# A change to a kernel

A Trainium2 kernel in raw Bass. Each change is traced through the code before it is run; then its result is given, and at the end why.

## The inputs

The reference program's inputs, by name, type and shape:

~~~text
x: float32 [4, 256, 128]
ctx_1024: float32 [4, 256, 128]
L0_attn_Wq: float32 [128, 128]
L0_attn_Wk: float32 [128, 128]
L0_attn_Wv: float32 [128, 128]
L0_attn_Wo: float32 [128, 128]
L0_xattn_W_kv: float32 [128, 256]
L0_xattn_W_q: float32 [128, 128]
L0_xattn_W_proj: float32 [128, 128]
L0_xattn_b_proj: float32 [128]
L0_ffn_gate_w: float32 [128, 8]
L0_ffn_w1: float32 [8, 128, 512]
L0_ffn_b1: float32 [8, 512]
L0_ffn_w2: float32 [8, 512, 128]
L0_ffn_b2: float32 [8, 128]
~~~

## The kernel

This version passes the check below. Parts that the changes do not touch are left out, as marked.

~~~python
from contextlib import ExitStack
import concourse.bass as bass
from concourse import mybir
ALU = mybir.AluOpType
ACT = mybir.ActivationFunctionType
AX_X = mybir.AxisListType.X
F32 = mybir.dt.float32
BF16 = mybir.dt.bfloat16
U32 = mybir.dt.uint32
NB, S, D = 4, 256, 128
P = 128
NT = S // P
NH, HD = 16, 8
NG, GH = 4, 4
NE, TOPK, FF = 8, 2, 512
NC = FF // P
NPART = 3
BLOCK = NPART * HD
ROWS = NPART * BLOCK
NFILL = NPART * NPART
MAXROW = ROWS
VW = 32
VC = HD + 1
NPAIR = NG // 2
SCALE = float(HD) ** -0.5
EPS = 1e-5
NHID = 4
NA = 3
UP_EARLY = 8
WARM = 16
MASKED = -2.0 ** 100
LARGEST = 2.0 ** 126
FFN_STEPS = ((-11, "u0"), (-10, "u1"), (-9, "u2"), (-8, "u3"), (-4, "u4"), (-3, "u5"), (-1, "u6"), (1, "u7 g0"),
             (2, "d0 g1 g2"), (3, "d1 d2 g3"), (4, "d3 g4 g5"), (5, "d4 s0 g6 g7"), (7, "u8 d5"), (8, "d6 u9 d7 d8"),
             (9, "s1 u10 d9 u11 d10 d11 s2"), (10, "u12 u13 d12 u14 d13 u15 d14 d15 s3"))
LAG = 11
NJOB = 2 * NB
GRP_UNITS = (3, 4)
def plan():
    extra, row_of = {}, {}
    def put(half, *step):
        extra.setdefault(half, []).append(step)
    start = [("keep_warm", 0, 0), ("ln_stats", 0, 0), ("constants", 0, 0), ("ln_apply", 0, 0), ("ln_turn", 0, 0),
             ("ln_stats", 0, 1), ("constants", 0, 1), ("ln_apply", 0, 1), ("qk_self", 0, 0), ("ln_turn", 0, 1),
             ("ctx_turn", 1, 0), ("ctx_turn", 1, 1), ("qk_cast", 0, 0), ("ln_stats", 0, 2), ("qk_self", 0, 1),
             ("ln_apply", 0, 2), ("ln_stats", 0, 3), ("stack_fill", 0, 0)]
    start += [("q_select", 0, 0, g, u) for g in range(2) for u in range(2)]
    start += [("ln_turn", 0, 2)]
    start += [("q_select", 0, 0, g, u) for g in range(2, NG) for u in range(2)]
    start += [("stack_put", 0, 1), ("stack_fill", 0, 1)]
    put(1, "v_self", 0, 0)
    put(2, "qk_self", 0, 2)
    put(2, "stack_get", 0, 1)
    put(3, "rope", 0, 2)
    put(3, "k_cross", 1, 0)
    put(4, "ln_apply", 0, 3)
# ... lines 57 to 70 left out
    put(9, "ctx_turn", 1, 3)
    put(10, "v_cross", 1, 2)
    put(12, "k_cross", 1, 3)
    put(13, "v_cross", 1, 3)
    put(13, "stack_write", 0, 3, 1)
    put(14, "stack_write", 0, 3, 0)
    put(16, "stack_read", 0, 3, 1)
    put(16, "stack_read", 0, 3, 0)
    for b in range(NB):
        put(16 + 3 * b, "k_split", 1, b)
        put(17 + 3 * b, "stack_write_k", 1, b)
    for b in range(1, NB):
        put(8 * b + 1, "v_self", 0, b)
# ... lines 84 to 104 left out
    last = 2 * NG * NJOB + LAG
    for half, names in FFN_STEPS:
# ... lines 107 to 115 left out
    for half in range(last + 24):
        units = []
        for kind, m in (("scores_max", half), ("scores_exp", half - LAG)):
# ... lines 119 to 122 left out
        if half in row_of:
            order.append(("max_rows", *row_of[half]))
        order += [step for _, step in sorted(units, key=lambda unit: unit[0])]
        if half in row_of:
# ... lines 127 to 133 left out
    count, total, steps = [0, 0], 0, []
# ... lines 135 to 143 left out
        st = dict(kind=kind, s=s, b=b, g=g[0] if g else 0, u=g[1] if len(g) > 1 else 0, misc=misc, unit=0,
                  norm=norms.get(kind, 0))
# ... lines 146 to 154 left out
def heads_of(g):
    k, j = divmod(g, 2)
    return [k * 2 * GH + 2 * i + j for i in range(GH)]
def unit_of(s, g, u):
    heads = heads_of(g)
    if s == 0 and u == 0:
        return heads, 0
    if s == 0:
        return heads[2 * (u - 1):2 * u], 1
    return heads[2 * (u % 2):2 * (u % 2) + 2], u // 2
def a_units_until(job):
    return sum(NG * GRP_UNITS[j // NB] for j in range(job + 1))
def b_units_until(group):
    return sum(GRP_UNITS[n // (NG * NB)] for n in range(group + 1))
def build(nc, x, ctx_in, w_self, w_cross, b_proj, rope, gate_w, w1_biases, w2, out):
    steps, a_total, b_total = plan()
    use = {(st["kind"], st["s"], st["b"]): st["misc"] for st in steps if st["misc"]}
    scratch = nc.dram_tensor("scratch", [2, NB, 2, NPART, P, S], BF16).ap()
    with ExitStack() as ctx:
        def sb(name, shape, dt=F32):
            return ctx.enter_context(nc.sbuf_tensor(name, shape, dt))
        def sem(name):
            return ctx.enter_context(nc.semaphore(name))
        def sems(name, n=NB):
            return [sem(f"{name}{i}") for i in range(n)]
        res = sb("res", [P, NB, NT, D])
# ... lines 181 to 184 left out
        gate_sb = sb("gate_sb", [P, NE])
        rope_sb = sb("rope_sb", [P, 2, S])
        bproj = sb("bproj", [P, D])
        ident = sb("ident", [P, P])
        ident16 = sb("ident16", [P, P], BF16)
        mask16 = sb("mask16", [P, GH, P], BF16)
        row_mask = sb("row_mask", [P, S])
        masked = sb("masked", [P, 2, 2 * S], BF16)
        mask16T = sb("mask16T", [P, GH, P], BF16)
        ones = sb("ones", [P, P])
        neg_half = sb("neg_half", [P, NT])
        euler = sb("euler", [P, NE])
        stats = sb("stats", [P, NB, NT, 6])
        mv = sb("mv", [P, NB, NT, 2])
        rstd = sb("rstd", [P, NB, NT])
# ... lines 200 to 202 left out
        rot = sb("rot", [P, 2, 2, 2, S])
        kc = sb("kc", [P, NB, S])
        hid = sb("hid", [P, NHID, NC, S])
        parts = hid[:, 0:3].rearrange("p n c t -> p (n c t)").bitcast(BF16).rearrange(
            "p (b w i t) -> p b w i t", b=NB, w=2, i=NPART)
        parts_ctx = sb("parts_ctx", [P, NB, NPART, S], BF16)
        stackQ = sb("stackQ", [MAXROW + 2, NB, NH, S], BF16)
        stackK = sb("stackK", [MAXROW + 2, NB, NH, S], BF16)
        ones16 = sb("ones16", [P, S], BF16)
        V = sb("V", [P, 2, NB, NT, NH // 2, 3 * VC])
        def values_in(s, b):
            both = V[:, s, b].rearrange("p t m c -> p (t m) c")
            whole = both[:, :, 0:HD]
            return bass.AP(whole.tensor, whole.offset, [whole.ap[0], whole.ap[1], [2 * VC, 2], [1, HD]])
        negmax = sb("negmax", [P, NB, NH, NT])
        maxT = sb("maxT", [NT * NH, NB, 2, P], BF16)
        E = sb("E", [P, 3, GH, NT, S])
# ... lines 220 to 229 left out
        NW = 6
        w1s = sb("w1s", [P, NW, FF + NC])
        w2s = sb("w2s", [P, NW, NC, D])
        psA = ctx.enter_context(nc.psum_tensor("psA", [P, NA, 512], F32))
        psB = ctx.enter_context(nc.psum_tensor("psB", [P, 2, 512], F32))
        psV = ctx.enter_context(nc.psum_tensor("psV", [P, 512], F32))
        psM = ctx.enter_context(nc.psum_tensor("psM", [P, 2, 512], F32))
        def own_q(b):
            return 0 if b == 0 else 16
        def own_k(b):
            return 16 * NFILL if b < 2 else 16 * NPART
        def select_bank(pair):
            return (psA[:, 0], psA[:, 1], psA[:, 2], psA[:, 0], psB[:, 0], psB[:, 1], psA[:, 1], psA[:, 2])[pair]
        def up_bank(q):
            if q < UP_EARLY:
                return psA[:, q % 2]
            return (psA[:, 0], psA[:, 1], psB[:, 0], psB[:, 1])[(q - UP_EARLY) % 4]
        def sum_bank(b):
            return psA[:, 2] if b % 2 == 0 else psV
        x_in, ctx_loaded = sems("x_in"), sem("ctx_loaded")
        wQK_in, wVO_in, wC_in, rope_in = sem("wQK_in"), sem("wVO_in"), sem("wC_in"), sem("rope_in")
        gate_in, bproj_in = sem("gate_in"), sem("bproj_in")
        ident_set, row_mask_set, consts, v_init, v_zeroed = sem("ident_set"), sem("row_mask_set"), sem("consts"), sem("v_init"), sem("v_zeroed")
        ones16_set, ones_in = sem("ones16_set"), sem("ones_in")
        misc_full, misc_taken = sems("misc_full", 2), sems("misc_taken", 2)
        var_ready, rstd_ready, xn_ready = sem("var_ready"), sem("rstd_ready"), sem("xn_ready")
        parts_k_self, parts_q_self = sems("parts_k_self"), sems("parts_q_self")
        scr_k_self, scr_q_self = sems("scr_k_self"), sems("scr_q_self")
        parts_k, parts_q, scr_k = sems("parts_k"), sems("parts_q"), sems("scr_k")
        rope_first, qk_full = sem("rope_first"), sem("qk_full")
# ... lines 260 to 263 left out
        a_full, a_taken = sem("a_full"), sem("a_taken")
        b_full, b_taken = sem("b_full"), sem("b_taken")
# ... lines 266 to 275 left out
        def thrice(s, b, i, n):
            src = scratch[s, b, 0, i:i + n]
            return bass.AP(src.tensor, src.offset, [[NH * S, n * HD], [0, NPART], [1, NH * S]])
        block = ctx.enter_context(nc.Block())
        @block.sync
        def _(sp):
            for b in range(NB):
                sp.dma_start(res[:, b], x[b].rearrange("(t p) d -> p t d", p=P)).then_inc(x_in[b], 16)
                if b == 0:
                    sp.dma_start(wQK[:, :, :], w_self[:, 0:4, :]).then_inc(wQK_in, 16)
                    sp.dma_start(rope_sb[:, :, :], rope).then_inc(rope_in, 16)
            sp.dma_start(ctx_tok[:, :, :, :],
                         ctx_in.rearrange("b (t p) d -> p (b t) d", p=P)).then_inc(ctx_loaded, 16)
            sp.dma_start(wVO[:, :, :], w_self[:, 4:6, :]).then_inc(wVO_in, 16)
            sp.dma_start(wC[:, :, :], w_cross).then_inc(wC_in, 16)
            sp.dma_start(gate_sb[:, :], gate_w).then_inc(gate_in, 16)
            sp.dma_start(bproj[:, :], b_proj.partition_broadcast(P)).then_inc(bproj_in, 16)
            def write_parts(s, b, which, src, done):
                sp.dma_start(scratch[s, b, which].rearrange("i p t -> p i t"), src).then_inc(done, 16)
            def read_q(s, b):
                sp.dma_start(stackQ[0:ROWS, b], thrice(s, b, 0, NPART)).then_inc(q_in[b], 16)
            def fill_k(b, i, r, ready):
                sp.wait_ge(ready, r + 1)
                sp.dma_start(stackK[i * BLOCK + r:(i + 1) * BLOCK:NPART, b], parts[:, b, 1, r]).then_inc(k_in[b], 16)
            def fill_q(b, i, r, ready):
                sp.wait_ge(ready, i + 1)
                sp.dma_start(stackQ[i * BLOCK + r:(i + 1) * BLOCK:NPART, b], parts[:, b, 0, i]).then_inc(q_in[b], 16)
            def read_k(s, b):
                src = scratch[s, b, 1]
                by_part = bass.AP(src.tensor, src.offset, [[NH * S, HD], [P * S, NPART], [1, NH * S]])
                for i in range(NPART):
                    r = i * NPART * HD
                    sp.dma_start(stackK[r:r + NPART * HD, b], by_part).then_inc(k_in[b], 16)
            sp.wait_ge(ones16_set, 1)
            for i in range(2):
                half = ones16[i * P // 2:(i + 1) * P // 2, :]
                sp.dma_start(stackK[MAXROW + i:MAXROW + i + 1].rearrange("o b h t -> o (b h) t"),
                             half).then_inc(ones_in, 16)
            for st in steps:
                kind, s, b = st["kind"], st["s"], st["b"]
                if kind == "stack_fill" and s == 0:
                    for r in range(NPART):
                        for i in range(NPART if b > 0 or r == 0 else NPART - 1):
                            fill_k(b, i, r, parts_k_self[b])
                if kind == "stack_fill" and s == 1:
                    for i in range(NPART):
                        for r in range(NPART):
                            fill_q(b, i, r, parts_q[b])
                if kind == "stack_write":
                    which = st["g"]
                    sp.wait_ge((parts_q_self[b], parts_k_self[b])[which], NPART)
                    write_parts(s, b, which, parts[:, b, which], (scr_q_self[b], scr_k_self[b])[which])
                if kind == "stack_read":
                    which = st["g"]
                    sp.wait_ge((scr_q_self[b], scr_k_self[b])[which], 16)
# ... lines 331 to 338 left out
                    sp.wait_ge(b_full, b_units_until(NG * (b + 1) - 1))
                    sp.wait_ge(scr_k[b], 16)
                    read_k(s, b)
                if kind == "max_rows":
                    bank, k = use[("max_turn", s, b)][0]
                    sp.wait_ge(misc_taken[bank], k)
                    for i in range(2):
                        sp.dma_start(stackQ[MAXROW + i:MAXROW + i + 1, b].rearrange("o h (t q) -> o (h t) q", t=NT),
                                     maxT[:, b, i, :]).then_inc(maxrow_in[b], 16)
                if kind == "route_pick":
                    sp.wait_ge(chosen, b + 1)
                    chosen_e = [sp.value_load(top_i[0:1, b, k:k + 1], min_val=0, max_val=NE - 1) for k in range(TOPK)]
                    for k, e in enumerate(chosen_e):
# ... lines 352 to 370 left out
        def _(pool):
            own = [0]
            def then(ins):
                own[0] += 1
                ins.then_inc(pool_own, 1)
                pool.wait_ge(pool_own, own[0])
            def split(src, dst, ready):
                pool.tensor_copy(dst[:, 0], src).then_inc(ready, 1)
                pool.wait_ge(ready, 1)
                then(pool.tensor_tensor(src, src, dst[:, 0], ALU.subtract))
                pool.tensor_copy(dst[:, 1], src).then_inc(ready, 1)
                pool.wait_ge(ready, 2)
                pool.tensor_tensor(dst[:, 2], src, dst[:, 1], ALU.subtract).then_inc(ready, 1)
            def causal(m, sign):
                pool.affine_select(out=m[:, :, :], in_=m[:, :, :], compare_op=ALU.is_ge, fill=MASKED, base=0,
                                   pattern=[[0, GH], [-sign, P]], channel_multiplier=sign).then_inc(consts, 1)
            then(pool.memset(neg_half[:, :], -0.5))
            then(pool.memset(ident[:, :], 0.0))
            pool.affine_select(out=ident[:, :], in_=ident[:, :], compare_op=ALU.not_equal, fill=1.0, base=0,
                               pattern=[[-1, P]], channel_multiplier=1).then_inc(ident_set, 1)
            pool.memset(ones16[:, :], 1.0).then_inc(ones16_set, 1)
            v_pairs = V[:, :, :, :, :, :].rearrange("p w b t m c -> p (w b t m) c")
            pool.memset(v_pairs[:, :, HD:VC], 1.0).then_inc(v_init, 1)
            pool.memset(v_pairs[:, :, 3 * VC - 1:3 * VC], 1.0).then_inc(v_init, 1)
            pool.memset(ones[:, :], 1.0).then_inc(consts, 1)
            pool.memset(euler[:, :], 2.718281828459045).then_inc(consts, 1)
            pool.memset(ident16[:, :], 0.0)
            then(pool.memset(row_mask[:, :], 0.0))
            then(pool.memset(mask16[:, :, :], 0.0))
            def rsqrt_var(n, b):
                pool.wait_ge(var_ready, n + 1)
                then(pool.tensor_scalar(rstd[:, b, :], mv[:, b, :, 1], EPS, None, ALU.add))
                pool.tensor_tensor(rstd[:, b, :], rstd[:, b, :], neg_half[:, :], ALU.pow).then_inc(rstd_ready, 1)
                pool.wait_ge(rstd_ready, n + 1)
            for st in steps:
                kind, s, b, g, misc = st["kind"], st["s"], st["b"], st["g"], st["misc"]
                if kind == "ln_stats":
                    rsqrt_var(st["norm"], b)
                if kind == "constants" and b == 0:
                    pool.affine_select(out=ident16[:, :], in_=ident16[:, :], compare_op=ALU.not_equal, fill=1.0, base=0,
                                       pattern=[[-1, P]], channel_multiplier=1).then_inc(consts, 1)
                    pool.wait_ge(one_hot_zeroed, 1)
                    pool.wait_ge(consts, 3)
                    middle = one_hot[:, :, 2 * BLOCK:3 * BLOCK].rearrange("p h (d r) -> p h d r", r=NPART)
                    by_head = ident16[:, :].rearrange("p (d h o) -> p h d o", h=NH, o=1)
                    pool.tensor_copy(middle, by_head.to_broadcast([P, NH, HD, NPART])).then_inc(one_hot_set, 1)
                    causal(mask16, 1)
                    pool.wait_ge(consts, 4)
                    pool.tensor_copy(row_mask[:, P:S], mask16[:, 0, :]).then_inc(row_mask_set, 1)
                if kind == "constants" and b == 1:
                    pool.memset(v_pairs[:, :, VC:2 * VC], 0.0).then_inc(v_init, 1)
                    then(pool.memset(mask16T[:, :, :], 0.0))
                    causal(mask16T, -1)
                if kind == "rope" or (kind == "qk_self" and b == 1):
                    pool.wait_ge(rope_first, b + 1)
                    both = ((1, parts_k_self[b]), (0, parts_q_self[b]))
                    for w, ready in both if b > 1 else both[::-1]:
                        cs, sn = rot[:, b % 2, 0, w], rot[:, b % 2, 1, w]
                        then(pool.tensor_tensor(cs, cs, sn, ALU.add))
                        split(cs, parts[:, b, w], ready)
                if kind == "q_cross":
# ... lines 432 to 437 left out
                    pool.tensor_tensor(res[:, b], res[:, b],
                                       bproj[:, :].rearrange("p (o d) -> p o d", o=1).to_broadcast([P, NT, D]),
                                       ALU.add).then_inc(bias_added, 1)
                if kind == "k_split":
                    for bank, k in use[("k_cross", s, b)]:
# ... lines 443 to 458 left out
        def _(dve):
            own = [0]
            def then(ins):
                own[0] += 1
                ins.then_inc(dve_own, 1)
                dve.wait_ge(dve_own, own[0])
            def split(src, dst, ready):
                dve.tensor_copy(dst[:, 0], src).then_inc(ready, 1)
                dve.wait_ge(ready, 1)
                then(dve.tensor_tensor(src, src, dst[:, 0], ALU.subtract))
                dve.tensor_copy(dst[:, 1], src).then_inc(ready, 1)
                dve.wait_ge(ready, 2)
                dve.tensor_tensor(dst[:, 2], src, dst[:, 1], ALU.subtract).then_inc(ready, 1)
            def rope_terms(banks, out, sem_done):
                as_is, turned = (banks[:, n].rearrange("p (w t) -> p w t", w=2) for n in range(2))
                dve.tensor_tensor(out[:, 0], as_is, rope_sb[:, 0:1, :].to_broadcast([P, 2, S]), ALU.mult)
                dve.tensor_tensor(out[:, 1], turned, rope_sb[:, 1:2, :].to_broadcast([P, 2, S]),
                                  ALU.mult).then_inc(sem_done, 1)
            dve.memset(psV[:, :], 0.0).then_inc(v_zeroed, 1)
            dve.memset(one_hot[:, :, :], 0.0).then_inc(one_hot_zeroed, 1)
            for st in steps:
# ... lines 480 to 491 left out
                if kind == "ln_apply":
                    dve.wait_ge(rstd_ready, st["norm"] + 1)
                    for t in range(NT):
                        last = dve.tensor_scalar(xn[:, b, t, :], res[:, b, t, :], mv[:, b, t, 0:1], rstd[:, b, t:t + 1],
                                                 ALU.subtract, ALU.mult)
                    last.then_inc(xn_ready, 1)
                if kind == "rope" or (kind == "qk_self" and b < 2):
                    if b == 0:
                        dve.wait_ge(rope_in, 16)
                    dve.wait_ge(qk_full, b + 1)
                    if b >= 2:
                        dve.wait_ge(parts_q_self[b - 2], NPART)
                    rope_terms(psB, rot[:, b % 2], rope_first)
                    if b < 2:
                        dve.wait_ge(rope_first, b + 1)
                        if b == 0:
                            both = ((1, parts_k_self[b]), (0, parts_q_self[b]))
                            for w, ready in both:
                                dve.tensor_tensor(rot[:, b, 0, w], rot[:, b, 0, w], rot[:, b, 1, w],
                                                  ALU.add).then_inc(first_sum, 1)
                            for n, (w, ready) in enumerate(both):
                                dve.wait_ge(first_sum, n + 1)
# ... lines 514 to 522 left out
                if kind == "scores_max":
                    u, bank = st["u"], unit % NA
                    dve.wait_ge(a_full, unit + 1)
                    heads, t = unit_of(s, g, u)
                    nh = len(heads)
                    scores = psA[:, bank].rearrange("p (h k) -> p h k", h=nh)
                    if s == 0:
                        keys = (t + 1) * P
                        if unit == 0:
                            dve.wait_ge(row_mask_set, 1)
                        if unit >= 2:
                            dve.wait_ge(a_taken, unit - 1)
                        for i, h in enumerate(heads):
                            last = dve.tensor_tensor_reduce(out=masked[:, unit % 2, i * keys:(i + 1) * keys], in0=scores[:, i, 0:keys],
                                                            in1=row_mask[:, S - keys:S], scale=-1.0, scalar=LARGEST,
                                                            op0=ALU.add, op1=ALU.min,
                                                            accum_out=negmax[:, b, h, t:t + 1])
                        last.then_inc(a_taken, 1)
                        continue
                    dve.tensor_reduce(negmax[:, b, heads[0]:heads[-1] + 1:2, t], scores, AX_X, ALU.max, negate=True).then_inc(a_taken, 1)
                if kind == "max_rows":
                    bank, k = use[("max_turn", s, b)][0]
                    dve.wait_ge(misc_full[bank], k)
                    if s == 1:
                        dve.wait_ge(maxrow_in[b], 32)
                    m = psM[0:NT * NH, bank, 0:P]
# ... lines 549 to 561 left out
                if kind == "o_proj":
# ... lines 563 to 566 left out
                    y = psM[:, bank, 0:S].rearrange("p (t d) -> p t d", t=NT)
                    dve.tensor_tensor(res[:, b], res[:, b], y, ALU.add).then_inc(misc_taken[bank], 1)
                    dve.wait_ge(misc_taken[bank], k)
                if kind == "route_mean":
# ... lines 571 to 602 left out
                if kind == "moe_out":
                    dve.wait_ge(down_done, 2 * TOPK * (b + 1))
                    dve.wait_ge(bias2_added, b + 1)
                    dve.tensor_tensor(res[:, b], res[:, b], sum_bank(b)[:, 0:S].rearrange("p (t d) -> p t d", t=NT),
                                      ALU.add).then_inc(y_taken, 1)
        @block.scalar
        def _(act):
            for st in steps:
                kind, s, b, g, misc, unit = st["kind"], st["s"], st["b"], st["g"], st["misc"], st["unit"]
                job = s * NB + b
                if kind == "ln_turn":
                    bank, k = misc[0]
                    act.wait_ge(misc_full[bank], k)
                    if s < 2:
                        act.activation(xnT[:, b, :], psM[:, bank, 0:S], ACT.Copy).then_inc(misc_taken[bank], 1)
                    else:
                        act.activation(xnT[:, b, :], psM[:, bank, 0:S], ACT.Copy,
                                       accum_out=seqsum[:, b, 0:1]).then_inc(misc_taken[bank], 1)
                if kind == "qk_cast":
                    for n, done in enumerate((first_sum, first_rest)):
                        for m, (w, ready) in enumerate(((1, parts_k_self[b]), (0, parts_q_self[b]))):
                            act.wait_ge(done, m + 1)
                            act.activation(parts[:, b, w, n], rot[:, b, 0, w], ACT.Copy).then_inc(ready, 1)
                if kind == "stack_fill" and s == 0 and b == 0:
                    for r in range(1, NPART):
                        act.wait_ge(parts_k_self[b], r + 1)
                        act.dma_start(stackK[2 * BLOCK + r:ROWS:NPART, b], parts[:, b, 1, r]).then_inc(k_in[b], 16)
                if kind == "q_select":
                    pair = 2 * g + st["u"]
                    h = heads_of(g)[2 * st["u"]]
                    act.wait_ge(q_selected, pair + 1)
                    act.activation(stackQ[0:ROWS, b, h:h + 3:2, :],
                                   select_bank(pair)[0:ROWS].rearrange("p (h t) -> p h t", h=2), ACT.Copy).then_inc(q_copied, 1)
                if kind == "stack_put":
                    act.wait_ge(parts_q_self[b], NPART)
                    act.dma_start(scratch[0, b, 0].rearrange("i p t -> p i t"),
                                  parts[:, b, 0]).then_inc(scr_q_self[b], 16)
                if kind == "stack_get":
                    act.wait_ge(scr_q_self[b], 16)
                    act.dma_start(stackQ[0:ROWS, b], thrice(s, b, 0, NPART)).then_inc(q_in[b], 16)
                if kind == "ctx_turn":
                    bank, k = misc[0]
                    act.wait_ge(misc_full[bank], k)
                    act.activation(ctxT[:, b, :], psM[:, bank, 0:S], ACT.Copy).then_inc(misc_taken[bank], 1)
                if kind in ("v_self", "v_cross"):
                    bank, k = misc[0]
                    act.wait_ge(misc_full[bank], k)
                    act.activation(values_in(s, b),
                                   psM[:, bank, 0:S].rearrange("p (m j d) -> p m j d", j=2, d=HD),
                                   ACT.Copy).then_inc(misc_taken[bank], 1)
                if kind == "k_cross":
                    bank, k = misc[0]
                    act.wait_ge(misc_full[bank], k)
                    act.activation(kc[:, b], psM[:, bank, 0:S], ACT.Copy).then_inc(misc_taken[bank], 1)
                if kind == "q_cross":
                    bank, k = misc[0]
                    act.wait_ge(misc_full[bank], k)
                    act.wait_ge(parts_q_self[2 + b] if b < 2 else parts_q[b - 2], NPART)
                    act.activation(rot[:, b % 2, 0, 0], psM[:, bank, 0:S], ACT.Copy).then_inc(misc_taken[bank], 1)
                if kind == "scores_exp":
                    grp = job * NG + g
                    u, bank = st["u"], unit % 2
                    if grp >= 3 and u == 0:
                        act.wait_ge(v_full, grp - 2)
                    act.wait_ge(b_full, unit + 1)
                    if s == 0 and u < 2:
                        dst = E[:, grp % 3, 2 * u:2 * u + 2, 0, :]
                    elif s == 0:
                        dst = E[:, grp % 3, :, 1, P:S]
                    else:
                        dst = E[:, grp % 3, 2 * (u % 2):2 * (u % 2) + 2, u // 2, :]
                    act.activation(dst, psB[:, bank].rearrange("p (h q) -> p h q", h=dst.shape[1]), ACT.Exp,
                                   scale=SCALE).then_inc(b_taken, 1)
                if kind == "values" and g % 2 == 1:
                    grp = job * NG + g
                    act.wait_ge(v_full, grp + 1)
                    if g == 1 and job >= 2:
                        for bank, k in use[("o_turn", *divmod(job - 2, NB))]:
                            act.wait_ge(misc_full[bank], k)
                    act.activation(oT[:, job % 2, g // 2, :], psV[:, 0:S], ACT.Copy).then_inc(v_taken, 1)
                if kind == "o_back":
                    bank, k = misc[0]
                    act.wait_ge(misc_full[bank], k)
                    act.activation(oNT[:, job % 2, :], psM[:, bank, 0:S], ACT.Copy).then_inc(misc_taken[bank], 1)
                if kind in ("moe_up", "moe_gelu"):
                    n = b * TOPK + s
# ... lines 689 to 703 left out
        def _(pe):
            def misc_free(bank, k):
                if k > 1:
                    pe.wait_ge(misc_taken[bank], k - 1)
            def taken(kind, s, b):
                for bank, k in use[(kind, s, b)]:
                    pe.wait_ge(misc_taken[bank], k)
            def turn(src, bank):
                for t in range(NT):
                    last = pe.transpose(psM[:, bank, t * P:(t + 1) * P], src[:, t, :], ident[:, :])
                return last
            for st in steps:
# ... lines 716 to 759 left out
                if kind == "q_cross":
                    taken("ln_turn", 1, b)
                    pe.matmul(psM[:, bank, 0:S], wC[:, 0, :], xnT[:, b, :], start=True,
                              stop=True).then_inc(misc_full[bank], 1)
                if kind == "keep_warm":
                    pe.wait_ge(ones16_set, 1)
                    for _ in range(WARM):
                        pe.matmul(psA[:, 0, 0:S], ones16[:, 0:P], ones16[:, :], start=True, stop=True)
# ... lines 768 to 783 left out
                    last.then_inc(q_selected, 1)
                if kind == "scores_max":
                    u, bank = st["u"], unit % NA
                    if g == 0 and u == 0:
                        if job > 0:
                            pe.wait_ge(q_in[b], own_q(b) + 16 * NFILL * s)
                        pe.wait_ge(k_in[b], own_k(b) + 16 * NPART * s)
                    if unit >= NA:
                        pe.wait_ge(a_taken, unit - NA + 1)
                    else:
                        pe.wait_ge(q_copied, (4, 7, 8)[unit])
                    heads, t = unit_of(s, g, u)
                    keys = (t + 1) * P if s == 0 else S
                    for i, h in enumerate(heads):
                        last = pe.matmul(psA[:, bank, i * keys:(i + 1) * keys], stackQ[0:ROWS, b, h, t * P:(t + 1) * P],
                                         stackK[0:ROWS, b, h, 0:keys], start=True, stop=True)
                    last.then_inc(a_full, 1)
                if kind == "max_turn":
                    pe.wait_ge(a_taken, a_units_until(job))
                    pe.transpose(psM[0:NT * NH, bank, 0:P], negmax[:, b], ident[:, :]).then_inc(misc_full[bank], 1)
                if kind == "scores_exp":
                    u, bank = st["u"], unit % 2
                    if g == 0 and u == 0:
                        pe.wait_ge(maxrow_in[b], 32 * (s + 1))
                    if unit >= 2:
                        pe.wait_ge(b_taken, unit - 1)
                    if s == 0:
                        heads, t, q0 = (heads_of(g)[2 * u:2 * u + 2], 0, 0) if u < 2 else (heads_of(g), 1, P)
                    else:
                        heads, t = unit_of(s, g, u)
                        q0 = 0
                    n = S - q0
                    if unit == 0:
                        pe.wait_ge(ones_in, 32)
                        pe.wait_ge(consts, 5)
                    if unit < 2:
                        pe.wait_ge(rope_first, NB)
                    for i, h in enumerate(heads):
                        last = pe.matmul(psB[:, bank, i * n:(i + 1) * n], stackK[:, b, h, t * P:(t + 1) * P],
                                         stackQ[:, b, h, q0:S], start=(s == 1 or i == 0), stop=(s == 1),
                                         skip_group_check=True)
                    if s == 0:
                        blocks = psB[:, bank].rearrange("p (h q) -> p h q", h=len(heads))[:, :, 0:P]
                        last = pe.matmul(blocks, ident16[:, :], mask16T[:, 0:len(heads), :], start=False, stop=True,
                                         skip_group_check=True)
                    last.then_inc(b_full, 1)
                if kind == "values":
                    grp = job * NG + g
                    if grp == 0:
                        pe.wait_ge(v_init, 3)
                        pe.wait_ge(v_zeroed, 1)
                    elif g % 2 == 0:
                        pe.wait_ge(v_taken, grp // 2)
                    if g == 0:
                        taken("v_self" if s == 0 else "v_cross", s, b)
                    pe.wait_ge(b_taken, b_units_until(grp))
                    j = g % 2
                    for t in range(NT):
# ... lines 842 to 848 left out
                if kind == "o_turn":
                    pe.wait_ge(v_taken, NPAIR * (job + 1))
                    for t in range(NT):
                        for i in range(NPAIR):
# ... lines 853 to 855 left out
                if kind == "o_back":
                    taken("o_turn", s, b)
                    turn(oN[:, job % 2], bank).then_inc(misc_full[bank], 1)
                if kind == "o_proj":
                    taken("o_back", s, b)
# ... lines 861 to 908 left out
def kernel(x, ctx_1024, L0_attn_Wq, L0_attn_Wk, L0_attn_Wv, L0_attn_Wo, L0_xattn_W_kv, L0_xattn_W_q,
# ... lines 910 to 936 left out
    args = [nc.dram_tensor(k, v.shape, mybir.dt.from_np(v.dtype), kind="ExternalInput").ap() for k, v in arrays.items()]
    out = nc.dram_tensor("out_dram", (NB, S, D), F32, kind="ExternalOutput").ap()
# ... lines 939 to 942 left out
~~~

## The check

Each version is built for the chip and then run in the instruction-level simulator with its race detector on. The run must end, and the outputs must be finite and agree with the reference within bounds. A version can fail by a data race, a semaphore race, a deadlock, NaN or inf, wrong values, a read of memory that it has not written, or a refusal by the build. The simulator fills memory that was never written with NaN and refuses most reads of bytes that still belong to an earlier tile. The race detector takes semaphore waits and drains, with what follows from them, as order. Queue order serves between TensorE's matmuls and transposes, except in the row-tile case below; on another engine it does not order a compute instruction's write after an earlier compute instruction's read, whatever the distance. It also counts as data races, when nothing orders them, two engines on one PSUM bank and 32-partition quadrant, reads included; two matmuls from different row tiles of one tiling mode into one bank and quadrant; and two Pool instructions in which different Q7 cores both read or both write the same 16 partitions, the cores being counted from each operand's start partition. A wait on an engine's compute instruction covers its earlier compute instructions. Most reads of SBUF or PSUM bytes last written under another tensor's name are refused, padding included.

## Change 1, to the kernel above

~~~diff
--- before.py
+++ after.py
@@ -19,6 +19,9 @@
 ROWS = NPART * BLOCK
 NFILL = NPART * NPART
 MAXROW = ROWS
+KEPT = 48
+CAUSAL = ROWS + KEPT
+STEP = 3
 VW = 32
 VC = HD + 1
 NPAIR = NG // 2
@@ -29,7 +32,10 @@
 UP_EARLY = 8
 WARM = 16
 MASKED = -2.0 ** 100
-LARGEST = 2.0 ** 126
+SHRINK = 2.0 ** -30
+KEY_TOP = 2.0 ** 73
+KEY_STEPS = ((3, 1.0), (2, 2.0 ** -73), (1, 0.0))
+QUERY_STEPS = ((3, -2.0 ** -93), (2, -2.0 ** -20), (1, -2.0 ** 53), (0, 0.0))
 FFN_STEPS = ((-11, "u0"), (-10, "u1"), (-9, "u2"), (-8, "u3"), (-4, "u4"), (-3, "u5"), (-1, "u6"), (1, "u7 g0"),
              (2, "d0 g1 g2"), (3, "d1 d2 g3"), (4, "d3 g4 g5"), (5, "d4 s0 g6 g7"), (7, "u8 d5"), (8, "d6 u9 d7 d8"),
              (9, "s1 u10 d9 u11 d10 d11 s2"), (10, "u12 u13 d12 u14 d13 u15 d14 d15 s3"))
@@ -47,7 +53,7 @@
     start += [("q_select", 0, 0, g, u) for g in range(2) for u in range(2)]
     start += [("ln_turn", 0, 2)]
     start += [("q_select", 0, 0, g, u) for g in range(2, NG) for u in range(2)]
-    start += [("stack_put", 0, 1), ("stack_fill", 0, 1)]
+    start += [("stack_put", 0, 1), ("stack_keep", 0, 0, 2), ("stack_fill", 0, 1), ("stack_keep", 0, 2, 1)]
     put(1, "v_self", 0, 0)
     put(2, "qk_self", 0, 2)
     put(2, "stack_get", 0, 1)
@@ -74,6 +80,7 @@
     put(13, "v_cross", 1, 3)
     put(13, "stack_write", 0, 3, 1)
     put(14, "stack_write", 0, 3, 0)
+    put(14, "stack_keep", 0, 3, 1)
     put(16, "stack_read", 0, 3, 1)
     put(16, "stack_read", 0, 3, 0)
     for b in range(NB):
@@ -188,9 +195,8 @@
         ident = sb("ident", [P, P])
         ident16 = sb("ident16", [P, P], BF16)
         mask16 = sb("mask16", [P, GH, P], BF16)
-        row_mask = sb("row_mask", [P, S])
-        masked = sb("masked", [P, 2, 2 * S], BF16)
-        mask16T = sb("mask16T", [P, GH, P], BF16)
+        kept_k = sb("kept_k", [KEPT, NT, P], BF16)
+        kept_q = sb("kept_q", [KEPT, NT, P], BF16)
         ones = sb("ones", [P, P])
         neg_half = sb("neg_half", [P, NT])
         euler = sb("euler", [P, NE])
@@ -206,8 +212,8 @@
         parts = hid[:, 0:3].rearrange("p n c t -> p (n c t)").bitcast(BF16).rearrange(
             "p (b w i t) -> p b w i t", b=NB, w=2, i=NPART)
         parts_ctx = sb("parts_ctx", [P, NB, NPART, S], BF16)
-        stackQ = sb("stackQ", [MAXROW + 2, NB, NH, S], BF16)
-        stackK = sb("stackK", [MAXROW + 2, NB, NH, S], BF16)
+        stackQ = sb("stackQ", [CAUSAL, NB, NH, S], BF16)
+        stackK = sb("stackK", [CAUSAL, NB, NH, S], BF16)
         ones16 = sb("ones16", [P, S], BF16)
         V = sb("V", [P, 2, NB, NT, NH // 2, 3 * VC])
         def values_in(s, b):
@@ -247,10 +253,10 @@
         def sum_bank(b):
             return psA[:, 2] if b % 2 == 0 else psV
         x_in, ctx_loaded = sems("x_in"), sem("ctx_loaded")
-        wQK_in, wVO_in, wC_in, rope_in = sem("wQK_in"), sem("wVO_in"), sem("wC_in"), sem("rope_in")
+        wQK_in, wVO_in, wC_in, rope_in, rope_shrunk = sem("wQK_in"), sem("wVO_in"), sem("wC_in"), sem("rope_in"), sem("rope_shrunk")
         gate_in, bproj_in = sem("gate_in"), sem("bproj_in")
-        ident_set, row_mask_set, consts, v_init, v_zeroed = sem("ident_set"), sem("row_mask_set"), sem("consts"), sem("v_init"), sem("v_zeroed")
-        ones16_set, ones_in = sem("ones16_set"), sem("ones_in")
+        ident_set, consts, v_init, v_zeroed = sem("ident_set"), sem("consts"), sem("v_init"), sem("v_zeroed")
+        ones16_set, kept_set, kept_in = sem("ones16_set"), sem("kept_set"), sems("kept_in")
         misc_full, misc_taken = sems("misc_full", 2), sems("misc_taken", 2)
         var_ready, rstd_ready, xn_ready = sem("var_ready"), sem("rstd_ready"), sem("xn_ready")
         parts_k_self, parts_q_self = sems("parts_k_self"), sems("parts_q_self")
@@ -306,11 +312,6 @@
                 for i in range(NPART):
                     r = i * NPART * HD
                     sp.dma_start(stackK[r:r + NPART * HD, b], by_part).then_inc(k_in[b], 16)
-            sp.wait_ge(ones16_set, 1)
-            for i in range(2):
-                half = ones16[i * P // 2:(i + 1) * P // 2, :]
-                sp.dma_start(stackK[MAXROW + i:MAXROW + i + 1].rearrange("o b h t -> o (b h) t"),
-                             half).then_inc(ones_in, 16)
             for st in steps:
                 kind, s, b = st["kind"], st["s"], st["b"]
                 if kind == "stack_fill" and s == 0:
@@ -321,6 +322,13 @@
                     for i in range(NPART):
                         for r in range(NPART):
                             fill_q(b, i, r, parts_q[b])
+                if kind == "stack_keep":
+                    n = st["g"]
+                    for stack, kept in ((stackQ, kept_q), (stackK, kept_k)):
+                        sp.wait_ge(kept_set, len(KEY_STEPS) + len(QUERY_STEPS) + 1)
+                        src = kept[:, :, :].rearrange("r n q -> r (n q)").rearrange("r (o q) -> r o q", o=1)
+                        sp.dma_start(stack[ROWS:CAUSAL, b:b + n].rearrange("r b h q -> r (b h) q"),
+                                     src.to_broadcast([KEPT, n * NH, S])).then_inc(kept_in[b], 16)
                 if kind == "stack_write":
                     which = st["g"]
                     sp.wait_ge((parts_q_self[b], parts_k_self[b])[which], NPART)
@@ -342,6 +350,8 @@
                 if kind == "max_rows":
                     bank, k = use[("max_turn", s, b)][0]
                     sp.wait_ge(misc_taken[bank], k)
+                    if s == 0 and b == 0:
+                        sp.wait_ge(kept_in[0], 32)
                     for i in range(2):
                         sp.dma_start(stackQ[MAXROW + i:MAXROW + i + 1, b].rearrange("o h (t q) -> o (h t) q", t=NT),
                                      maxT[:, b, i, :]).then_inc(maxrow_in[b], 16)
@@ -374,6 +384,7 @@
                 own[0] += 1
                 ins.then_inc(pool_own, 1)
                 pool.wait_ge(pool_own, own[0])
+            made = [0]
             def split(src, dst, ready):
                 pool.tensor_copy(dst[:, 0], src).then_inc(ready, 1)
                 pool.wait_ge(ready, 1)
@@ -395,8 +406,14 @@
             pool.memset(ones[:, :], 1.0).then_inc(consts, 1)
             pool.memset(euler[:, :], 2.718281828459045).then_inc(consts, 1)
             pool.memset(ident16[:, :], 0.0)
-            then(pool.memset(row_mask[:, :], 0.0))
             then(pool.memset(mask16[:, :, :], 0.0))
+            def stairs(rows, steps):
+                for least, below in steps:
+                    pool.affine_select(out=rows[:, :, :], in_=rows[:, :, :], compare_op=ALU.is_ge, fill=below,
+                                       base=2 * STEP - least, pattern=[[0, NT], [1, P]],
+                                       channel_multiplier=-STEP).then_inc(kept_set, 1)
+                    made[0] += 1
+                    pool.wait_ge(kept_set, made[0])
             def rsqrt_var(n, b):
                 pool.wait_ge(var_ready, n + 1)
                 then(pool.tensor_scalar(rstd[:, b, :], mv[:, b, :, 1], EPS, None, ALU.add))
@@ -415,12 +432,13 @@
                     by_head = ident16[:, :].rearrange("p (d h o) -> p h d o", h=NH, o=1)
                     pool.tensor_copy(middle, by_head.to_broadcast([P, NH, HD, NPART])).then_inc(one_hot_set, 1)
                     causal(mask16, 1)
-                    pool.wait_ge(consts, 4)
-                    pool.tensor_copy(row_mask[:, P:S], mask16[:, 0, :]).then_inc(row_mask_set, 1)
                 if kind == "constants" and b == 1:
                     pool.memset(v_pairs[:, :, VC:2 * VC], 0.0).then_inc(v_init, 1)
-                    then(pool.memset(mask16T[:, :, :], 0.0))
-                    causal(mask16T, -1)
+                    then(pool.memset(kept_k[:, :, :], KEY_TOP))
+                    then(pool.memset(kept_q[:, :, :], 0.0))
+                    stairs(kept_k, KEY_STEPS)
+                    stairs(kept_q, QUERY_STEPS)
+                    pool.memset(kept_k[0:2], 1.0).then_inc(kept_set, 1)
                 if kind == "rope" or (kind == "qk_self" and b == 1):
                     pool.wait_ge(rope_first, b + 1)
                     both = ((1, parts_k_self[b]), (0, parts_q_self[b]))
@@ -497,7 +515,7 @@
                     last.then_inc(xn_ready, 1)
                 if kind == "rope" or (kind == "qk_self" and b < 2):
                     if b == 0:
-                        dve.wait_ge(rope_in, 16)
+                        dve.wait_ge(rope_shrunk, 1)
                     dve.wait_ge(qk_full, b + 1)
                     if b >= 2:
                         dve.wait_ge(parts_q_self[b - 2], NPART)
@@ -526,20 +544,8 @@
                     heads, t = unit_of(s, g, u)
                     nh = len(heads)
                     scores = psA[:, bank].rearrange("p (h k) -> p h k", h=nh)
-                    if s == 0:
-                        keys = (t + 1) * P
-                        if unit == 0:
-                            dve.wait_ge(row_mask_set, 1)
-                        if unit >= 2:
-                            dve.wait_ge(a_taken, unit - 1)
-                        for i, h in enumerate(heads):
-                            last = dve.tensor_tensor_reduce(out=masked[:, unit % 2, i * keys:(i + 1) * keys], in0=scores[:, i, 0:keys],
-                                                            in1=row_mask[:, S - keys:S], scale=-1.0, scalar=LARGEST,
-                                                            op0=ALU.add, op1=ALU.min,
-                                                            accum_out=negmax[:, b, h, t:t + 1])
-                        last.then_inc(a_taken, 1)
-                        continue
-                    dve.tensor_reduce(negmax[:, b, heads[0]:heads[-1] + 1:2, t], scores, AX_X, ALU.max, negate=True).then_inc(a_taken, 1)
+                    keys = (t + 1) * P if s == 0 else S
+                    dve.tensor_reduce(negmax[:, b, heads[0]:heads[-1] + 1:2, t], scores[:, :, 0:keys], AX_X, ALU.max, negate=True).then_inc(a_taken, 1)
                 if kind == "max_rows":
                     bank, k = use[("max_turn", s, b)][0]
                     dve.wait_ge(misc_full[bank], k)
@@ -618,6 +624,9 @@
                     else:
                         act.activation(xnT[:, b, :], psM[:, bank, 0:S], ACT.Copy,
                                        accum_out=seqsum[:, b, 0:1]).then_inc(misc_taken[bank], 1)
+                if kind == "qk_self" and b == 0:
+                    act.wait_ge(rope_in, 16)
+                    act.activation(rope_sb[:, :, :], rope_sb[:, :, :], ACT.Copy, scale=SHRINK).then_inc(rope_shrunk, 1)
                 if kind == "qk_cast":
                     for n, done in enumerate((first_sum, first_rest)):
                         for m, (w, ready) in enumerate(((1, parts_k_self[b]), (0, parts_q_self[b]))):
@@ -672,7 +681,7 @@
                     else:
                         dst = E[:, grp % 3, 2 * (u % 2):2 * (u % 2) + 2, u // 2, :]
                     act.activation(dst, psB[:, bank].rearrange("p (h q) -> p h q", h=dst.shape[1]), ACT.Exp,
-                                   scale=SCALE).then_inc(b_taken, 1)
+                                   scale=SCALE if s == 1 else SCALE / SHRINK ** 2).then_inc(b_taken, 1)
                 if kind == "values" and g % 2 == 1:
                     grp = job * NG + g
                     act.wait_ge(v_full, grp + 1)
@@ -787,6 +796,10 @@
                     if g == 0 and u == 0:
                         if job > 0:
                             pe.wait_ge(q_in[b], own_q(b) + 16 * NFILL * s)
+                        if job == 0:
+                            pe.wait_ge(consts, 4)
+                        elif s == 0:
+                            pe.wait_ge(kept_in[b if b > 1 else 0], 32)
                         pe.wait_ge(k_in[b], own_k(b) + 16 * NPART * s)
                     if unit >= NA:
                         pe.wait_ge(a_taken, unit - NA + 1)
@@ -794,9 +807,21 @@
                         pe.wait_ge(q_copied, (4, 7, 8)[unit])
                     heads, t = unit_of(s, g, u)
                     keys = (t + 1) * P if s == 0 else S
+                    if s == 1 or b == 0:
+                        spans = [(0, keys, ROWS)]
+                    else:
+                        spans = [(k, P, CAUSAL if k == t * P else ROWS) for k in range(0, keys, P)]
+                    by_product = s == 0 and b == 0
                     for i, h in enumerate(heads):
-                        last = pe.matmul(psA[:, bank, i * keys:(i + 1) * keys], stackQ[0:ROWS, b, h, t * P:(t + 1) * P],
-                                         stackK[0:ROWS, b, h, 0:keys], start=True, stop=True)
+                        for k, n, rows in spans:
+                            last = pe.matmul(psA[:, bank, i * keys + k:i * keys + k + n],
+                                             stackQ[0:rows, b, h, t * P:(t + 1) * P], stackK[0:rows, b, h, k:k + n],
+                                             start=(not by_product or i == 0), stop=not by_product,
+                                             skip_group_check=True)
+                    if by_product:
+                        blocks = psA[:, bank].rearrange("p (h k) -> p h k", h=len(heads))[:, :, t * P:(t + 1) * P]
+                        last = pe.matmul(blocks, ident16[:, :], mask16[:, 0:len(heads), :], start=False, stop=True,
+                                         skip_group_check=True)
                     last.then_inc(a_full, 1)
                 if kind == "max_turn":
                     pe.wait_ge(a_taken, a_units_until(job))
@@ -814,18 +839,18 @@
                         q0 = 0
                     n = S - q0
                     if unit == 0:
-                        pe.wait_ge(ones_in, 32)
-                        pe.wait_ge(consts, 5)
+                        pe.wait_ge(kept_in[0], 32)
                     if unit < 2:
                         pe.wait_ge(rope_first, NB)
+                    if s == 1:
+                        spans = [(0, S, MAXROW + 2)]
+                    else:
+                        spans = [(q, P, CAUSAL if q == t * P else MAXROW + 2) for q in range(q0, S, P)]
                     for i, h in enumerate(heads):
-                        last = pe.matmul(psB[:, bank, i * n:(i + 1) * n], stackK[:, b, h, t * P:(t + 1) * P],
-                                         stackQ[:, b, h, q0:S], start=(s == 1 or i == 0), stop=(s == 1),
-                                         skip_group_check=True)
-                    if s == 0:
-                        blocks = psB[:, bank].rearrange("p (h q) -> p h q", h=len(heads))[:, :, 0:P]
-                        last = pe.matmul(blocks, ident16[:, :], mask16T[:, 0:len(heads), :], start=False, stop=True,
-                                         skip_group_check=True)
+                        for q, w, rows in spans:
+                            last = pe.matmul(psB[:, bank, i * n + q - q0:i * n + q - q0 + w],
+                                             stackK[0:rows, b, h, t * P:(t + 1) * P], stackQ[0:rows, b, h, q:q + w],
+                                             start=True, stop=True)
                     last.then_inc(b_full, 1)
                 if kind == "values":
                     grp = job * NG + g
~~~

### Trace

1. Diff, in order:
   - Constants: KEPT=48, CAUSAL=72+48=120, STEP=3, SHRINK=2^-30, KEY_TOP, three KEY_STEPS, four QUERY_STEPS; LARGEST goes.
   - Plan: three `stack_keep` steps.
   - SBUF: `row_mask`, `masked`, `mask16T` go; `kept_k`, `kept_q` [48,2,128] come; both stacks grow from 74 to 120 partitions.
   - Semaphores: `rope_shrunk`, `kept_set`, `kept_in[4]` come; `row_mask_set`, `ones_in` go.
   - SP: the ones DMAs go; keep DMAs come; `max_rows` gains a wait.
   - Pool: `stairs`, the memsets, `made`.
   - DVE: `rope_shrunk` wait; one `tensor_reduce` for every unit.
   - ACT: in-place scaling of `rope_sb`; a new Exp scale.
   - PE: `scores_max` spans of 72 or 120 rows, mask product for job 0; `scores_exp` spans of 74 or 120 rows, no mask product.

2. Space and rows. Per partition 1024+2048+1024 bytes go and 512+512 come; taller stacks cost no more bytes per partition. 120 rows fit 128 partitions. Contractions of 72, 74 and 120 rows all start at partition 0 and exceed 64, so no smaller row tile is involved.

3. Do the stairs give a causal mask? The kept condition is 6-least-3r+q >= 0. With i=r-2 that is q >= 3i+least.
   - Key row: q<=3i gives 0, 3i+1 gives 2^-73, 3i+2 gives 1, from 3i+3 gives 2^73.
   - Query row: 3i gives -2^53, 3i+1 gives -2^-20, 3i+2 gives -2^-93, all else 0.
   - Query 3i: key 3i gives 0, 3i+1 gives -2^-20, 3i+2 gives -2^53, later -2^126.
   - Query 3i+1: key 3i+1 gives -2^-93, 3i+2 gives -2^-20, later -2^53.
   - Query 3i+2: keys 3i+1 and 3i+2 give -2^-166 (vanishing) and -2^-93, later -2^-20.

   Real scores are scaled by 2^-60, so -2^-20 means -2^40 and -2^-93 means -2^-33, which is negligible. The last queries, 126 and 127, use i=42, row 44 of 48. All constants are powers of two within bf16's exponent range.

4. Rows 0 and 1 of the kept tiles land on stack rows 72 and 73. For r=1 and least=3 the condition is q>=0, so nothing is filled: `kept_q` stays 0 there. `pool.memset(kept_k[0:2], 1.0)` gives the ones that the max rows need. In `scores_max` these rows add 0, because `max_rows` for that batch comes after all its `a_taken`.

5. Counts. `kept_set` gets 3+4 from `stairs` and 1 from the memset, 8 in all. SP waits for 3+4+1=8. `made` runs 1..7 with a wait after each, and both memsets go through `then`, so each in-place select follows its predecessor. The final memset follows a wait that covers the `kept_k` selects. All start at partition 0, so each Q7 core keeps its own partitions.

6. `consts`: ones, euler, ident16, mask16 make 4. Job 0 waits for 4 in `scores_max`, covering both product operands. The old wait for 5 is gone with `mask16T`. Any use in the left-out lines cannot be checked.

7. Keep DMAs. Step ("stack_keep",0,0,2) has b=0, n=2: destination [48,32,256], source [48,1,256] broadcast over 32. The destination is contiguous past the partition and names each element once. Two DMAs bring `kept_in[0]` to 32; b=2 and b=3 have their own, with n=1. Descriptors are about 48*32/16=96 per engine, small.

8. Who reads those rows first? Job 0's maxima read rows 0:72. Job 1 waits for `kept_in[0]`, jobs 2 and 3 for their own index. Job 0's exp waits `kept_in[0]` at unit 0. The later exp steps on the same PE queue follow those waits. No unwritten row is read.

9. Could a keep DMA land after the max rows? For b=0 SP has `sp.wait_ge(kept_in[0], 32)`, which also serves b=1. For b=2 and 3 the chain is PE's `kept_in` wait, `a_full`, `a_taken`, `max_turn`, `misc_taken`, then the SP DMA. The write order is closed. In cross-attention only 74 rows are read, and the s=1 max rows are written after PE's transpose, which follows the s=0 exp matmuls in PE order.

10. Deadlock? SP's first keep waits for Pool's `constants` at b=1. Pool reaches it after two `ln_stats` and `one_hot_zeroed`, and neither needs a later SP step; batch 0's stack fill is already issued. ACT scales rope at `qk_self` b=0, ahead of `qk_cast`, after only `ln_turn` 0. DVE's wait for `rope_shrunk` therefore opens.

11. Rope scaling in place: ACT waits for the full 16 and DVE reads after `rope_shrunk`; the printed Pool code reads `rot`, not `rope_sb`. Scaling by 2^-30 is exact, and third-part products near 2^-92 remain normal. Cross queries do not pass through rope, and the Exp scale stays SCALE for s=1.

12. Job 0 product: for unit 0, four matmuls of 128 columns, `start` only at i=0. The Trainium skill's PSUM page says `first_mm` clears the bank's bits over the quadrants written, and later writes without it overwrite where bits are clear. So heads 1..3 overwrite, then ident16 times mask16 adds -2^100 where key>query. Units 1 and 2 use two heads of 256 columns with blocks [128:256]. The shapes agree.

13. Exp products now use `start=True` per disjoint span. This clears bits, not data, and nothing accumulates later. For u<2 spans are q=0 with 120 rows and q=128 with 74; for u=2 only q=128 with 120 rows, t=1. Columns run i*n+q-q0, filling 512.

14. DVE reduce: bank view (h k), keys 128 with four heads or 256 with two; output has heads at step 2. Removed waits protected `row_mask` and the double-buffered `masked`, both gone. Bank reuse still waits for `a_taken, unit-NA+1`.

15. Can infinity harm? -2^126 in PSUM is finite. Times about 2^58.5 it becomes -inf inside the affine. The skill's ScalarE page gives exp of -inf as 0, so E gets 0. Visible scores never meet it. Whether the simulator objects to that internal overflow is the residual doubt.

16. No fault was found. The riskiest new access is the keep DMA writing rows 72 and 73 beside the max rows, closed by `sp.wait_ge(kept_in[0], 32)` and, for later batches, by PE's `kept_in` wait. The second risk is the overflow inside Exp, which should yield zero. The forecast is a pass.

Verdict before the run: it passes the check (chance of passing: 80 in 100).

### Result

The version produced NaN or inf.

~~~text
NonfiniteError: dt.float32@psB_set:[[1024, 128], [1, 512]]_scaled_and_biased has 5334 nonfinite elements, 8.1390380859375%
~~~

## Trying a fix

Step 15 names it: `psB_set` is the Exp input, and the simulator rejects the infinity that -2^126 times `SCALE / SHRINK ** 2` makes. Keys from 3i+3 behind query 3i number 2667 per diagonal block; two heads give the message's 5334.

~~~diff
--- before.py
+++ after.py
@@ -34,7 +34,7 @@
 MASKED = -2.0 ** 100
 SHRINK = 2.0 ** -30
-KEY_TOP = 2.0 ** 73
-KEY_STEPS = ((3, 1.0), (2, 2.0 ** -73), (1, 0.0))
-QUERY_STEPS = ((3, -2.0 ** -93), (2, -2.0 ** -20), (1, -2.0 ** 53), (0, 0.0))
+KEY_TOP = 2.0 ** 54
+KEY_STEPS = ((3, 1.0), (2, 2.0 ** -54), (1, 0.0))
+QUERY_STEPS = ((3, -2.0 ** -94), (2, -2.0 ** -40), (1, -2.0 ** 14), (0, 0.0))
 FFN_STEPS = ((-11, "u0"), (-10, "u1"), (-9, "u2"), (-8, "u3"), (-4, "u4"), (-3, "u5"), (-1, "u6"), (1, "u7 g0"),
              (2, "d0 g1 g2"), (3, "d1 d2 g3"), (4, "d3 g4 g5"), (5, "d4 s0 g6 g7"), (7, "u8 d5"), (8, "d6 u9 d7 d8"),
~~~

The largest product becomes 2^14 times 2^54, or 2^68, and after the Exp scale 2^126.5, which is finite. The weakest masked product is -2^-40, about -2^18.5 after scaling, so its exponential is still zero. The largest visible leak is 2^-94, or 2^-34 in real scores. No count or space changes. What remains is a second fault that the early stop hid, such as a race around the keep DMAs in later batches. Chance of passing: 84 in 100.

The patched version passed the check.

The run confirms that the overflow is gone and that no other fault shows; it was not run on a chip. The patch cures the fault: every masked sum stays finite through the Exp scale, and the causal rows and `SHRINK` remain. It gives up mask strength, the weakest falling from 2^40 to 2^20 in real-score units, still ample. `MASKED` needs no mending, since in the printed code it enters only the sums that the job 0 maxima are taken over, where a visible score always wins.

## Why change 1 failed

The rule is the simulator's, as the message shows: an infinity on the way fails, here in the scaled input of Exp. Before the change the mask product added `MASKED`, -2^100, and `scale=SCALE` shrank it, so the input stayed finite. The Trainium skill's ScalarE page gives 0 for exp of -Inf, measured after the affine, so a chip should write the intended zeros. By that page only the checker objects; this version was not run on a chip.

The trace in hindsight. Step 15 reached the overflow and then closed it: "it becomes -inf inside the affine" and "exp of -inf as 0, so E gets 0". It assumed that a harmless final value satisfies the check, and left as "residual doubt" whether the simulator objects. The check's text lists "NaN or inf" as a failure beside its demand for finite outputs and makes no exception for an intermediate, so that doubt deserved far more weight than a pass at 80 in 100 gave it.

Step 3 derived -2^126 correctly but tested the constants only for bf16 range and mask strength, not through the new scale. Step 11 noted the cross-attention scale but did not carry the self-attention scale to the masked entries. Step 16 then ranked an ordered DMA above this certain overflow, so its pass does not follow from step 15. The product table in step 3, the byte counts in step 2 and the semaphore counts in step 5 hold on recount, and the patched version passed with the order of steps 8 and 9 unchanged.

To carry over. When a change moves a scale factor into an activation over masked scores, multiply the largest mask magnitude by that scale and compare with the fp32 limit. A check that refuses inf on the way is not met by exp turning -inf into 0.
